# A change to a kernel

A Trainium2 kernel in Tile for eight cores. Each change is traced through the code before it is run; then its result is given, and at the end why.

## The inputs

From the reference program:

~~~python
kernel_name = 'mk_sandwich_d1_jaxref_r4_2e5e98'
~~~

The reference program's inputs, by name, type and shape, before any split over the cores:

~~~text
L0_attn_hidden: bfloat16 [8, 512, 256]
L0_attn_norm1_w: bfloat16 [256]
L0_attn_norm2_w: bfloat16 [256]
L0_attn_g_wq: bfloat16 [256, 256]
L0_attn_g_kv_down: bfloat16 [256, 64]
L0_attn_g_k_up: bfloat16 [64, 64]
L0_attn_g_v_up: bfloat16 [64, 64]
L0_attn_g_wo: bfloat16 [256, 256]
L0_attn_l_wq: bfloat16 [256, 256]
L0_attn_l_wk: bfloat16 [256, 64]
L0_attn_l_wv: bfloat16 [256, 64]
L0_attn_l_wo: bfloat16 [256, 256]
L0_ffn_gate_w: bfloat16 [256, 8]
L0_ffn_w1: bfloat16 [8, 256, 1024]
L0_ffn_w2: bfloat16 [8, 1024, 256]
L0_ffn_w3: bfloat16 [8, 256, 1024]
~~~

## The kernel

This version passes the check below. Parts that the changes do not touch are left out, as marked.

~~~python
from contextlib import ExitStack
import numpy as np
import ml_dtypes
from concourse import mybir
import concourse.bass as bass
from concourse.replica_groups import (
    PhysicalAddress,
    get_dma_mask_from_physical,
    logical_to_physical_core_id,
)
F = mybir.dt.float32
R = mybir.dt.float32r
B = mybir.dt.bfloat16
# ... lines 14 to 19 left out
def _consts():
# ... lines 21 to 29 left out
    tabs = np.zeros((128, 1024), np.float32)
    for li, base in enumerate((1e6, 1e4)):
        inv = (1.0 / np.float32(base) ** (np.arange(0, 16, 2, dtype=np.float32) / np.float32(16))).astype(np.float32)
# ... lines 33 to 38 left out
        tabs[:, 512 * li : 512 * li + 512] = np.tile(tab, (4, 1))
# ... lines 40 to 52 left out
    return f, sel, tabs, m.astype(ml_dtypes.bfloat16)
def kernel(tc, ins, outs):
    nc = tc.nc
    cf, cs_, ctb, cm = _consts()
    cf_d = nc.inline_tensor(cf, name="cst_f")
    csel_d = nc.inline_tensor(cs_, name="cst_s")
    ctab_d = nc.inline_tensor(ctb, name="cst_t")
    cm_d = nc.inline_tensor(cm, name="cst_m")
    I = {k[3:]: v for k, v in ins.items()}
    G, V, S, T = nc.gpsimd, nc.vector, nc.scalar, nc.tensor
    with ExitStack() as es:
        P = es.enter_context(tc.sbuf_pool(name="sb", bufs=1))
# ... lines 65 to 68 left out
        every = D.tile([NCH, 8, 128 * CW, 256], B, name="every", addr_space="Local")
        cc = es.enter_context(tc.collective(replica_groups=[list(range(8))], shared_outs=[every[:]], sems=NCH))
        x = P.tile([128, 4, 256], B, name="x")
        mk = P.tile([128, 1002], B, name="mk")
        w1 = P.tile([128, 8, 2, 1024], B, name="w1")
        w3 = P.tile([128, 8, 2, 1024], B, name="w3")
        w2 = P.tile([128, 8, 8, 256], B, name="w2")
        gw_b = P.tile([128, 2, 8], B, name="gw_b")
        bias = P.tile([128, 4], F, name="bias")
        tmp4 = P.tile([128, 4], F, name="tmp4")
        tmp4b = P.tile([128, 4], F, name="tmp4b")
        h = P.tile([128, 4, 256], F, name="h")
        xn = P.tile([128, 4, 256], F, name="xn")
        xsb = P.tile([128, 4, 256], B, name="xsb")
        posm = P.tile([128, 4, 8], F, name="posm")
        pg = P.tile([128, 2, 4, 8], B, name="pg")
        iop = P.tile([128, 2], F, name="iop")
        scr = D.tile([8, 2, 512], B, name="scr", addr_space="Local")
        yo = P.tile([128, 4, 256], B, name="yo")
        fl = P.tile([128, 8], F, name="fl")
        good = P.tile([128, 8], F, name="good")
        flag = P.tile([1, 1], mybir.dt.int32, name="flag")
        V.memset(bias[:, 0:1], 1e-5)
        V.memset(bias[:, 1:2], 1e-6)
        V.memset(bias[:, 2:3], -4.0)
        V.memset(bias[:, 3:4], 1e-11)
        V.memset(fl[:], 0.0)
        def attention(safe):
            with ExitStack() as ph:
                attention_body(safe, ph)
        def attention_body(safe, ph):
            sfx = "r" if safe else ""
            Q = ph.enter_context(tc.sbuf_pool(name="at" + sfx, bufs=1))
            Q2 = ph.enter_context(tc.sbuf_pool(name="at2" + sfx, bufs=2))
            PS = ph.enter_context(tc.psum_pool(name="ps" + sfx, bufs=1))
# ... lines 104 to 132 stand in the diff
                    nc.sync.dma_start(out=wo_b[32 * g : 32 * g + 32, li], in_=I[nm][64 * g : 64 * g + 64, :].rearrange("(pr r) n -> r pr n", r=32))
            nc.sync.dma_start(out=nw[:, 1, :], in_=I["attn_norm2_w"][:].rearrange("(k p) -> p k", p=128))
            nc.sync.dma_start(out=wq_b[:, 1], in_=I["attn_l_wq"][:, :].rearrange("(k p) n -> p k n", p=128))
            lkv_b = Q.tile([128, 2, 2, 64], B, name="lkv_b")
            nc.sync.dma_start(out=lkv_b[:, 0], in_=I["attn_l_wk"][:, :].rearrange("(k p) n -> p k n", p=128))
            nc.sync.dma_start(out=lkv_b[:, 1], in_=I["attn_l_wv"][:, :].rearrange("(k p) n -> p k n", p=128))
            if not safe:
                nc.sync.dma_start(out=gw_b[:], in_=I["ffn_gate_w"][:, :].rearrange("(k p) e -> p k e", p=128))
                for e in range(8):
# ... lines 142 to 173 stand in the diff
                dr = d[:, :, :, 1].rearrange("p a n (i two) -> p a n i two", two=2)
                sr = src.rearrange("p a n (i two) -> p a n i two", two=2)
                for w in range(2):
                    G.tensor_copy(dr[:, :, :, :, w], sr[:, :, :, :, 1 - w])
            def wq_build(li):
                rotcols(
                    wqc[:, li].rearrange("p t k (g c) -> p t (k g) c", g=4),
                    wq_b[:, li].rearrange("p k (g t d) -> p t (k g) d", g=4, t=4),
                )
# ... lines 183 to 215 stand in the diff
                am = Q.tile([128, 3, 128], F, name="am")
                G.memset(am[:], 0.0)
                for g in range(4):
                    G.memset(am[32 * g : 32 * g + 1, 1], 1.0)
                G.tensor_copy(onerow[:], am[:, 1])
                G.affine_select(out=am[:, 2], in_=am[:, 0], pattern=[[1, 128]], compare_op=ALU.is_ge, fill=-1e30, base=-65, channel_multiplier=-1)
                G.affine_select(out=am[:, 0], in_=am[:, 0], pattern=[[-1, 128]], compare_op=ALU.is_ge, fill=-1e30, base=0, channel_multiplier=1)
                G.affine_select(out=am[:, 1], in_=am[:, 0], pattern=[[1, 128]], compare_op=ALU.is_ge, fill=-1e30, base=63, channel_multiplier=-1)
            def row_maxima(li, qcr, t):
                cols = Q.tile([128, 4, 128], F, name="mxc", tag="mxc")
                V.memset(cols[:], 0.0)
                for i in range(4):
                    for g in range(4):
                        r = slice(32 * g, 32 * g + 32)
                        k0 = 0 if li == 0 else max(0, 128 * i - 128)
                        n = 128 * i + 128 - k0
                        ps = acc()
                        T.matmul(ps[:, 0:n], qcr[r, t, 128 * i : 128 * i + 128], qcr[r, 4, k0 : k0 + n], start=True, stop=True)
                        sm = Q2.tile([128, 512], F, name="sm", tag="sm", bufs=1)
                        if n > 128 and li == 0:
                            V.tensor_copy(sm[:, 0 : n - 128], ps[:, 0 : n - 128])
                        elif n > 128:
                            V.tensor_add(sm[:, 0:128], ps[:, 0:128], am[:, 2])
                        V.tensor_add(sm[:, n - 128 : n], ps[:, n - 128 : n], am[:, li])
                        V.tensor_reduce(out=cols[:, i, 32 * g : 32 * g + 1], in_=sm[:, 0:n], axis=AX.X, op=ALU.max)
                pt = acc()
                for i in range(4):
                    T.transpose(pt[:, 128 * i : 128 * i + 128], cols[:, i], ident)
                negmax = Q.tile([128, 512], R, name="negmax", tag="negmax")
# ... lines 245 to 262 stand in the diff
                kb = acc()
# ... lines 264 to 269 stand in the diff
                def square(t):
# ... lines 271 to 280 stand in the diff
                    rt = Q.tile([32, 512], F, name="rt" + nm)
                    rs = Q.tile([32, 512], R, name="rs" + nm)
                    S.activation(out=rt[:], in_=ss[0:32], func=ACT.Ln, bias=bias[0:32, 1:2])
                    S.activation(out=rs[:], in_=rt[:], func=ACT.Exp, scale=-0.5)
                    return rs
                def bcast(t, rs):
                    bc = acc()
                    T.matmul(bc[:], sel[0:20, t], rs[0:20], start=True, stop=True)
# ... lines 289 to 350 stand in the diff
                segs = ((0,), (1,), (2, 3)) if li == 0 else ((0, 1), (2, 3))
                NS = len(segs)
                nd = {}
                negmax = {}
                def score(t, si, blk, pt):
                    js = segs[si]
                    if safe and si == 0 and blk == 0:
                        negmax[t] = row_maxima(li, qcr, t)
                    sc = big()
                    o = 0
                    for j in js:
                        for b in range(2):
                            r = slice(64 * blk + 32 * b, 64 * blk + 32 * b + 32)
                            T.matmul(sc[:, b, o : o + wid[j]], qcr[r, 4, 128 * j : 128 * j + 128], qcr[r, t, 128 * j : 128 * j + wid[j]], start=True, stop=not safe)
                            if safe:
                                T.matmul(sc[:, b, o : o + wid[j]], onerow[r, :], negmax[t][r, 128 * j : 128 * j + wid[j]], start=False, stop=True)
                        o += wid[j]
                    S.activation(out=pt[:, 2 * blk : 2 * blk + 2, 0:o], in_=sc[:, :, 0:o], **EXP)
                def mask(si, pt):
                    js = segs[si]
                    if li == 0 and len(js) == 1:
                        pm, m = pt[:, :, 0:128], mk[:, 0:128].unsqueeze(1).to_broadcast([128, 4, 128])
                    elif li == 0:
                        pm = pt[:].rearrange("p g (u c) -> p g u c", u=2)[:, :, :, 0:128]
                        m = mk[:, 0:128].unsqueeze(1).unsqueeze(1).to_broadcast([128, 4, 2, 128])
                    elif si == 0:
                        pm = pt[:].rearrange("p g (u c) -> p g u c", u=2)
                        m = mk[:, 128:320].unsqueeze(1).unsqueeze(1).to_broadcast([128, 4, 2, 192])
                    else:
                        pm, m = pt[:, :, 0:320], mk[:, 128:448].unsqueeze(1).to_broadcast([128, 4, 320])
                    V.tensor_mul(pm, pm, m)
                def pv(t, si, pt, i):
                    pr, tt = t // 2, t % 2
                    if (tt, si, i) == (0, 0, 0):
                        nd[pr] = (ndt(), ndt())
                    lo = 16 if tt == 0 else 0
                    o = 0
                    for j in segs[si]:
                        q0, w = 128 * j, wid[j]
                        for g in range(4):
                            lhs = vp[:, li, j, g, lo : lo + 32] if i == 1 else onp[:, lo : lo + 32]
                            T.matmul(nd[pr][i][32 * g : 32 * g + 32, q0 : q0 + w], lhs, pt[:, g, o : o + w], start=(tt, j) == (0, 0), stop=(tt, j) == (1, 3), skip_group_check=True)
                        o += w
                lds = [Q2.tile([128, 512], F, name="ld", tag="ld", bufs=2) for _ in range(2)]
                def guard(pr):
                    if not safe:
                        V.tensor_reduce(out=fl[:, 2 * li + pr : 2 * li + pr + 1], in_=lds[pr][:], axis=AX.X, op=ALU.max, apply_absolute_value=True)
                def finish(pr, c0, c1):
                    den, num = nd[pr]
                    ld = lds[pr]
                    rec = Q2.tile([128, 512], F, name="rec", bufs=1)
                    S.activation(out=ld[:, c0:c1], in_=den[:, c0:c1], func=ACT.Ln)
                    S.activation(out=rec[:, c0:c1], in_=ld[:, c0:c1], func=ACT.Exp, scale=-1.0)
                    V.tensor_mul(at[:, pr, c0:c1], num[:, c0:c1], rec[:, c0:c1])
                LAG = 0 if safe else 2
                steps = [(t, si) for t in range(4) for si in range(NS)]
                pts = {}
                for n in range(len(steps) + LAG):
                    old = steps[n - LAG] if n >= LAG else None
                    if n < len(steps):
                        t, si = steps[n]
                        pt = pts[n] = Q2.tile([128, 4, 512 if li == 0 else 384], B, name="pt", tag="pt", bufs=2 if safe else 4)
                        score(t, si, 0, pt)
                    if old and not safe:
# ... lines 415 to 427 stand in the diff
                            pv(*old, pts[n - LAG], 0)
                        pv(*old, pts[n - LAG], 1)
# ... lines 430 to 475 stand in the diff
                gw = Q.tile([128, 2, 8], R, name="gw")
                G.tensor_copy(gw[:], gw_b[:])
# ... lines 478 to 487 stand in the diff
                    mv, r, n, tm = (lnw[k + which] for k in ("mv", "r", "n", "t"))
                    sl = slice(2 * half, 2 * half + 2)
                    G.tensor_scalar(n[:, sl], mv[:, sl, 0], -1.0, None, ALU.mult)
                    G.tensor_mul(n[:, sl], n[:, sl], r[:, sl])
                    for t in range(2 * half, 2 * half + 2):
                        S.activation(out=xm[:, t], in_=x[:, t], func=ACT.Identity, bias=lnw["n1"][:, t : t + 1])
                def residual_half(half):
                    for t in range(2 * half, 2 * half + 2):
                        V.scalar_tensor_tensor(h[:, t], h[:, t], lnw["r1"][:, t : t + 1], xm[:, t], ALU.mult, ALU.add)
                def norm_half(half):
                    for t in range(2 * half, 2 * half + 2):
                        V.tensor_scalar(xn[:, t], h[:, t], lnw["mv2"][:, t, 0:1], lnw["r2"][:, t : t + 1], ALU.subtract, ALU.mult)
                        G.tensor_copy(xsb[:, t], xn[:, t])
                def trans_half(half):
                    ps = acc()
                    for kt in range(2):
                        for t in range(2):
                            T.transpose(ps[:, 256 * kt + 128 * t : 256 * kt + 128 * t + 128], xn[:, 2 * half + t, 128 * kt : 128 * kt + 128], ident)
                    S.activation(out=xsT[:, half], in_=ps[:].rearrange("p (k c) -> p k c", k=2), func=ACT.Copy)
                def half_done(half):
# ... lines 508 to 514 stand in the diff
                stats_half(h, "2", 1)
                norm_half(0)
                trans_half(0)
                norm_half(1)
                trans_half(1)
                pl = acc()
                for t in range(4):
                    for kt in range(2):
                        T.matmul(pl[:, 8 * t : 8 * t + 8], xsT[:, t // 2, kt, 128 * (t % 2) : 128 * (t % 2) + 128], gw[:, kt], start=kt == 0, stop=kt == 1)
                mx = Q.tile([128, 4, 8], F, name="mx")
                mi = Q.tile([128, 4, 8], mybir.dt.uint32, name="mi")
                lg = Q.tile([128, 4, 8], F, name="lg")
                guard1(1)
                V.tensor_copy(lg[:], pl[:, 0:32].rearrange("p (t e) -> p t e", t=4))
                for t in range(4):
                    V.max(out=mx[:, t], in_=lg[:, t])
                for t in range(4):
                    V.max_index(out=mi[:, t], in_max=mx[:, t], in_values=lg[:, t])
                mif = Q.tile([128, 4, 2], F, name="mif")
                V.tensor_copy(mif[:], mi[:, :, 0:2])
                iota8 = mk[:, 992:1000].unsqueeze(1).to_broadcast([128, 4, 8])
                oh1 = Q.tile([128, 4, 8], F, name="oh1")
                oh2 = Q.tile([128, 4, 8], F, name="oh2")
                V.tensor_tensor(oh1[:], iota8, mif[:, :, 0:1].to_broadcast([128, 4, 8]), ALU.is_equal)
                V.tensor_tensor(oh2[:], iota8, mif[:, :, 1:2].to_broadcast([128, 4, 8]), ALU.is_equal)
                selb = Q.tile([128, 4, 8], B, name="selb")
                V.tensor_add(selb[:], oh1[:], oh2[:])
                pp = acc()
                T.matmul(pp[:, 0:32], mk[:, 448:576], selb[:].rearrange("p t e -> p (t e)"), start=True, stop=False, skip_group_check=True)
                for u in range(3):
                    T.matmul(pp[:, 8 * u + 8 : 32].rearrange("p (t e) -> p t e", e=8), mk[:, 576:704], selb[:, u : u + 1].to_broadcast([128, 3 - u, 8]), start=False, stop=u == 2, skip_group_check=True)
                dl = Q.tile([128, 4, 1], F, name="dl")
                V.tensor_sub(dl[:], mx[:, :, 1:2], mx[:, :, 0:1])
                S.activation(out=dl[:], in_=dl[:], func=ACT.Exp)
                V.scalar_tensor_tensor(posm[:], pp[:, 0:32].rearrange("p (t e) -> p t e", t=4), 1.0, selb[:], ALU.add, ALU.mult)
                g1 = Q.tile([128, 4, 1], F, name="g1")
                G.tensor_scalar(g1[:], dl[:], 1.0, None, ALU.add)
                V.reciprocal(g1[:], g1[:])
                G.tensor_mul(dl[:], dl[:], g1[:])
                G.tensor_mul(oh1[:], oh1[:], g1[:].to_broadcast([128, 4, 8]))
                G.tensor_mul(oh2[:], oh2[:], dl[:].to_broadcast([128, 4, 8]))
                G.tensor_add(pg[:, 1], oh1[:], oh2[:])
        def rsq(out, in_, beps, tmp, scale=1.0):
            S.activation(out=tmp, in_=in_, func=ACT.Ln, bias=beps, scale=scale)
            S.activation(out=out, in_=tmp, func=ACT.Exp, scale=-0.5)
        def raise_flag(W2, PA):
# ... lines 561 to 563 left out
            one = W2.tile([128, 1], F, name="one", bufs=1)
            V.memset(one[:], 1.0)
            ps = PA.tile([128, 257], F, name="yp", tag="m", bufs=2)
            T.matmul(ps[0:1, 0:5], one[:], good[:, 0:5], start=True, stop=True)
            fs = W2.tile([1, 1], F, name="fs", bufs=1)
            V.tensor_reduce(out=fs[:], in_=ps[0:1, 0:5], axis=AX.X, op=ALU.add)
            V.tensor_copy(flag[:], fs[:])
        def experts(safe):
            with ExitStack() as xs:
                experts_body(safe, xs)
        def experts_body(safe, xs):
            sfx = "r" if safe else ""
            W2 = xs.enter_context(tc.sbuf_pool(name="wk" + sfx, bufs=2, reuse_waits="tile"))
            PA = xs.enter_context(tc.psum_pool(name="pa" + sfx, bufs=1))
            oacc = [PA.tile([128, 2, 256], F, name="oacc%d" % i) for i in range(2)]
            CAP = 160
            ib = mk[:, 704:832]
            def combine(ct, yb, first, last):
                for t in range(4):
                    T.matmul(oacc[t // 2][:, t % 2], ct[:, 128 * t : 128 * t + 128], yb[:], start=first and t % 2 == 0, stop=last, skip_group_check=True)
            def window():
                xgs, hts, cts = {}, {}, {}
                rows = W2.tile([128, 8, 2, 512], B, name="rows", bufs=1)
                rowq = W2.tile([128, 2, 2, 512], B, name="rowq", bufs=1)
                def gather(e):
                    oh = W2.tile([128, 4, CAP], B, name="oh", tag="oh", bufs=3)
# ... lines 590 to 592 left out
                    for kt in range(2):
                        for t in range(4):
                            T.matmul(xg[:, kt], xsb[:, t, 128 * kt : 128 * kt + 128], oh[:, t], start=t == 0, stop=t == 3)
                    xgs[e] = W2.tile([128, 2, CAP], B, name="xgb", tag="xgb", bufs=3)
                    S.activation(out=xgs[e][:], in_=xg[:], func=ACT.Copy)
                def spread():
                    G.tensor_copy(pg[:, 0], posm[:])
                    tp = PA.tile([64, 128], B, name="tp", tag="m", bufs=2)
                    T.transpose(tp[:], pg[:].rearrange("p w t e -> p (w t e)"), ib)
                    tps = W2.tile([64, 128], B, name="tps", bufs=1)
                    S.activation(out=tps[:], in_=tp[:], func=ACT.Copy)
                    for w in range(2):
                        nc.sync.dma_start(out=scr[:, w].rearrange("e (t c) -> t e c", t=4), in_=tps[32 * w : 32 * w + 32, :])
                    for e0, e1 in ((0, 1), (1, 4)):
                        nc.sync.dma_start(out=rows[:, e0:e1], in_=scr[e0:e1].rearrange("(a e) w c -> a e w c", a=1).to_broadcast([128, e1 - e0, 2, 512]))
                    for k in range(4):
                        nc.sync.dma_start(
                            out=rowq[32 * k : 32 * k + 32].rearrange("p q w c -> p q (w c)"),
                            in_=scr[:].rearrange("(a q k) w c -> k a q (w c)", a=1, k=4)[k].to_broadcast([32, 2, 1024]),
                        )
                    nc.sync.dma_start(out=rows[:, 4:8], in_=scr[4:8].rearrange("(a e) w c -> a e w c", a=1).to_broadcast([128, 4, 2, 512]))
                def up(e):
                    hT = hts[e] = W2.tile([128, 8, CAP], B, name="hT", tag="hT", bufs=8)
                    for f0 in (0, 3, 6):
                        nf = min(3, 8 - f0)
                        pa = PA.tile([128, 3, CAP], F, name="pa", tag="pa", bufs=2)
                        pb = PA.tile([128, 3, CAP], F, name="pb", tag="pb", bufs=2)
                        for dst, w in ((pa, w1), (pb, w3)):
                            for f in range(nf):
                                for kt in range(2):
                                    c0 = 128 * (f0 + f)
                                    T.matmul(dst[:, f], w[:, e, kt, c0 : c0 + 128], xgs[e][:, kt], start=kt == 0, stop=kt == 1)
                        sa = W2.tile([128, 3, CAP], B, name="sa")
                        S.activation(out=sa[:, 0:nf], in_=pa[:, 0:nf], func=ACT.Silu)
                        V.tensor_mul(hT[:, f0 : f0 + nf], sa[:, 0:nf], pb[:, 0:nf])
                def gated(row, col):
                    ct = W2.tile([128, 512], B, name="ct", tag="ct", bufs=3)
                    V.scalar_tensor_tensor(ct[:], row[:, 0], iop[:, col : col + 1], row[:, 1], ALU.is_equal, ALU.mult)
                    return ct
                def down(e):
                    ct = gated(rows[:, e], 0)
                    yp = PA.tile([128, 256], F, name="yp", tag="m", bufs=2)
                    for f in range(8):
                        T.matmul(yp[:], hts[e][:, f, 0:128], w2[:, e, f], start=f == 0, stop=f == 7)
                    yb = W2.tile([128, 256], B, name="yb")
                    S.activation(out=yb[:], in_=yp[:], func=ACT.Copy)
                    return ct, yb
                def down_rest(q):
                    ct = gated(rowq[:, q], 1)
                    yp = PA.tile([128, 256], F, name="yp", tag="m", bufs=2)
                    for f in range(8):
                        for k in range(4):
                            T.matmul(yp[32 * k : 32 * k + 32, :], hts[4 * q + k][:, f, 128:160], w2[:, 4 * q + k, f], start=f == 0, stop=f == 7, skip_group_check=True)
                    yb = W2.tile([128, 256], B, name="yb")
                    S.activation(out=yb[:], in_=yp[:], func=ACT.Copy)
# ... lines 648 to 653 left out
                for e in range(8):
# ... lines 655 to 658 left out
                    if e == 6:
                        tc.keep_in_program_order(S.preload_act_table_set("natural_log_exp_and_others"))
                    if todo:
                        combine(*todo.pop(0), e == 1 and not safe, False)
                    todo.append(down(e))
                    if e == 2 and not safe:
                        raise_flag(W2, PA)
                    if e in (4, 7):
                        todo.append(down_rest(e // 5))
                while todo:
                    a = todo.pop(0)
                    combine(*a, False, not todo and not safe)
            tc.keep_in_program_order(S.preload_act_table_set("silu_and_others"))
            if not safe:
                with tc.manual_schedule(engines={mybir.EngineType.PE}):
                    window()
            else:
                zt = W2.tile([128, 512], B, name="zt", bufs=1)
                V.memset(zt[:], 0.0)
                for i in range(2):
                    T.matmul(oacc[i][:].rearrange("p t d -> p (t d)"), zt[:, 0:128], zt[:], start=True, stop=False, skip_group_check=True)
# ... lines 680 to 685 left out
            for c in range(2):
                sl = slice(2 * c, 2 * c + 2)
                for t in range(2 * c, 2 * c + 2):
                    st = W2.tile([128, V.BN_STATS_DIM], F, name="bnst")
# ... lines 690 to 693 left out
            for c in range(2):
                sl = slice(2 * c, 2 * c + 2)
# ... lines 696 to 705 left out
        for arm in tc.SwitchCoreId([mybir.EngineType.Pool]):
            r = arm.logical % 8
            node = arm.pa.node_id
            dst = logical_to_physical_core_id(arm.logical - r, node)
            pa = PhysicalAddress.from_phys(dst, node_id=node)
# ... lines 711 to 733 left out
~~~

## The check

Each version is built for the chip and then run in the instruction-level simulator with its race detector on. The run must end, and the outputs must be finite and agree with the reference within bounds. A version can fail by a data race, a semaphore race, a deadlock, NaN or inf, wrong values, a read of memory that it has not written, or a refusal by the build. The simulator fills memory that was never written with NaN and refuses most reads of bytes that still belong to an earlier tile. Tile gives a tile its slot at its first write; tiles of one tag take their slots in the order in which the code first writes them, while other ready work may be reordered; a deadlock over slots is found when the kernel is built.

## Change 1, to the kernel above

~~~diff
--- before.py
+++ after.py
@@ -104,29 +104,36 @@
             big = lambda: PS.tile([128, 2, 512], F, name="big", tag="big", bufs=2)
             acc = lambda: PS.tile([128, 512], F, name="acc", tag="acc", bufs=2)
             ndt = lambda: PS.tile([128, 512], F, name="nd", tag="nd", bufs=2)
+            wm = Q.tile([128, 128], B, name="wm")
+            V.memset(wm[:], 0.5)
+            identF = Q.tile([128, 128], F, name="identF")
+            ib0 = Q.tile([128, 128], B, name="ib0")
+            G.memset(identF[:], 0.0)
+            G.affine_select(out=identF[:], in_=identF[:], pattern=[[-1, 128]], compare_op=ALU.not_equal, fill=1.0, base=0, channel_multiplier=1)
+            G.tensor_copy(ib0[:], identF[:])
             S.preload_act_table_set("natural_log_exp_and_others")
             xv = I["attn_hidden"][0].rearrange("(t p) d -> p t d", p=128)
             if not safe:
                 nc.sync.dma_start(out=x[:, 0:2], in_=xv[:, 0:2])
                 S.dma_start(out=x[:, 2:4], in_=xv[:, 2:4])
-            wq_b = Q.tile([128, 2, 2, 256], B, name="wq_b")
-            nc.sync.dma_start(out=wq_b[:, 0], in_=I["attn_g_wq"][:, :].rearrange("(k p) n -> p k n", p=128))
-            cs = Q.tile([128, 512], R, name="cs")
-            G.dma_start(out=cs[:], in_=cf_d[:, :])
             kvd_b = Q.tile([128, 2, 64], B, name="kvd_b")
             nc.sync.dma_start(out=kvd_b[:], in_=I["attn_g_kv_down"][:, :].rearrange("(k p) n -> p k n", p=128))
-            nw = Q.tile([128, 2, 2], B, name="nw")
-            nc.sync.dma_start(out=nw[:, 0, :], in_=I["attn_norm1_w"][:].rearrange("(k p) -> p k", p=128))
+            wq_b = Q.tile([128, 2, 2, 256], B, name="wq_b")
+            S.dma_start(out=wq_b[:, 0], in_=I["attn_g_wq"][:, :].rearrange("(k p) n -> p k n", p=128))
             up_b = Q.tile([64, 2, 64], B, name="up_b")
             nc.sync.dma_start(out=up_b[:, 0, :], in_=I["attn_g_k_up"][:, :])
             nc.sync.dma_start(out=up_b[:, 1, :], in_=I["attn_g_v_up"][:, :])
+            nw = Q.tile([128, 2, 2], B, name="nw")
+            nc.sync.dma_start(out=nw[:, 0, :], in_=I["attn_norm1_w"][:].rearrange("(k p) -> p k", p=128))
+            cs = Q.tile([128, 384], R, name="cs")
+            G.dma_start(out=cs[:], in_=cf_d[:, 128:512])
             tabs = Q.tile([128, 2, 512], F, name="tabs")
             S.dma_start(out=tabs[:, 0], in_=ctab_d[:, 0:512])
             sel = Q.tile([32, 5, 128], R, name="sel")
             G.dma_start(out=sel[:], in_=csel_d[:, :].rearrange("p (t c) -> p t c", t=5))
             if not safe:
                 S.dma_start(out=mk[:], in_=cm_d[:, :])
-            S.dma_start(out=tabs[:, 1], in_=ctab_d[:, 512:1024])
+            nc.sync.dma_start(out=tabs[:, 1], in_=ctab_d[:, 512:1024])
             wo_b = Q.tile([128, 2, 2, 256], B, name="wo_b")
             for li, nm in enumerate(("attn_g_wo", "attn_l_wo")):
                 for g in range(4):
@@ -142,32 +149,28 @@
                     nc.sync.dma_start(out=w1[:, e], in_=I["ffn_w1"][e].rearrange("(k p) f -> p k f", p=128))
                     nc.sync.dma_start(out=w3[:, e], in_=I["ffn_w3"][e].rearrange("(k p) f -> p k f", p=128))
                     nc.sync.dma_start(out=w2[:, e], in_=I["ffn_w2"][e].rearrange("(k p) d -> p k d", p=128))
-            wm = Q.tile([128, 128], B, name="wm")
-            V.memset(wm[:], 0.5)
+            ident = identF[:]
+            zsum = cs[:, 0:256]
+            psm = cs[:, 256:384]
+            nwf = Q.tile([128, 2, 2], F, name="nwf")
+            wqc = Q.tile([128, 2, 4, 2, 128], R, name="wqc")
+            kupv = Q.tile([64, 256], R, name="kupv")
+            kvdT = Q.tile([64, 256], R, name="kvdT")
+            wkv = Q.tile([128, 2, 256], R, name="wkv")
+            wkc = Q.tile([128, 2, 128], R, name="wkc")
+            wv = Q.tile([128, 2, 64], R, name="wv")
+            wo = Q.tile([128, 2, 2, 256], R, name="wo")
+            vp = Q.tile([128, 2, 4, 4, 48], B, name="vp")
+            onp = Q.tile([128, 48], B, name="onp")
+            V.memset(vp[:], 0.0)
+            V.memset(onp[:], 0.0)
+            V.memset(onp[:, 16:32], 1.0)
+            G.tensor_copy(kupv[:, 192:256], vp[0:64, 0, 0, 0:2, 0:32])
             def warm(n):
                 if not safe:
                     ps = acc()
                     for _ in range(n):
                         T.matmul(ps[:], wm[:], wm[:].unsqueeze(1).to_broadcast([128, 4, 128]), start=True, stop=True)
-            ident = cs[:, 0:128].bitcast(F)
-            zsum = cs[:, 128:384]
-            psm = cs[:, 384:512]
-            nwf = Q.tile([128, 2, 2], F, name="nwf")
-            wqc = Q.tile([128, 2, 4, 2, 128], R, name="wqc")
-            kvd = Q.tile([128, 2, 128], R, name="kvd")
-            kupc = Q.tile([64, 128], R, name="kupc")
-            vup = Q.tile([64, 64], R, name="vup")
-            wkc = Q.tile([128, 2, 128], R, name="wkc")
-            wv = Q.tile([128, 2, 64], R, name="wv")
-            wo = Q.tile([128, 2, 2, 256], R, name="wo")
-            zz = Q.tile([128, 2, 64], F, name="zz")
-            vp = Q.tile([128, 2, 4, 4, 48], B, name="vp")
-            onp = Q.tile([128, 48], B, name="onp")
-            G.memset(zz[:], 0.0)
-            G.memset(vp[:], 0.0)
-            G.memset(onp[:], 0.0)
-            G.memset(onp[:, 16:32], 1.0)
-            G.tensor_copy(kvd[:, :, 64:128], zz[:])
             def rotcols(dst, src):
                 d = dst.rearrange("p a n (h c) -> p a n h c", h=2)
                 G.tensor_copy(d[:, :, :, 0], src)
@@ -183,33 +186,37 @@
             def v4(ap):
                 return ap.rearrange("p (a g c) -> p a g c", a=1, g=4)
             epsI = Q.tile([128, 128], R, name="epsI")
-            G.tensor_scalar(epsI[:], cs[:, 0:128].bitcast(F), 1e-6, None, ALU.mult)
+            G.tensor_scalar(epsI[:], identF[:], 1e-6, None, ALU.mult)
+            rotcols(v4(kupv[:, 0:128]), v4(up_b[:, 0]))
+            G.tensor_copy(kupv[:, 128:192], up_b[:, 1])
+            G.tensor_copy(nwf[:, 0], nw[:, 0])
             wq_build(0)
-            G.tensor_copy(kvd[:, :, 0:64], kvd_b[:])
-            G.tensor_copy(nwf[:, 0], nw[:, 0])
-            rotcols(v4(kupc[:]), v4(up_b[:, 0]))
-            G.tensor_copy(vup[:], up_b[:, 1])
-            G.tensor_copy(wo[:, 0], wo_b[:, 0])
-            def ln_stats(src, nm):
-                mv = Q.tile([128, 4, 2], F, name=nm + "_mv")
-                for t in range(4):
-                    st = Q2.tile([128, V.BN_STATS_DIM], F, name="bnst")
-                    V.bn_stats(out=st[:], in_=src[:, t, :])
-                    V.bn_aggr(out=mv[:, t, :], in_=st[:])
-                return mv
-            mv = ln_stats(x, "ln0")
+            mv = Q.tile([128, 4, 2], F, name="ln0_mv")
+            nm = Q.tile([128, 4], F, name="nm")
             eb = Q.tile([128, 4], F, name="eb")
             ebr = Q.tile([128, 4, 128], R, name="ebr")
             rv = Q.tile([128, 4], F, name="rv")
             rstd = Q.tile([128, 4], F, name="rstd0")
-            for t in range(4):
-                V.tensor_scalar(xn[:, t], x[:, t], mv[:, t, 0:1], None, ALU.subtract)
+            def pair_stats(out, ins):
+                sts = [Q2.tile([128, V.BN_STATS_DIM], F, name="bnst%d" % i, tag="bnst%d" % i) for i in range(len(ins))]
+                for st, a in zip(sts, ins):
+                    V.bn_stats(out=st[:], in_=a)
+                for st, o in zip(sts, out):
+                    V.bn_aggr(out=o, in_=st[:])
+            for half in range(2):
+                ts = (2 * half, 2 * half + 1)
+                pair_stats([mv[:, t, :] for t in ts], [x[:, t, :] for t in ts])
+                V.tensor_scalar(nm[:, ts[0] : ts[1] + 1], mv[:, ts[0] : ts[1] + 1, 0], -1.0, None, ALU.mult)
+                V.tensor_scalar(xn[:, ts[0]], x[:, ts[0]], mv[:, ts[0], 0:1], None, ALU.subtract)
+                S.activation(out=xn[:, ts[1]], in_=x[:, ts[1]], func=ACT.Identity, bias=nm[:, ts[1] : ts[1] + 1])
             G.tensor_scalar(eb[:], mv[:, :, 1], 1.0 + 1e-6, 1e-11, ALU.mult, ALU.add)
             G.tensor_copy(ebr[:], eb[:].unsqueeze(2).to_broadcast([128, 4, 128]))
-            rsq(rv[:], mv[:, :, 1], bias[:, 3:4], tmp4b[:], 1.0 + 1e-6)
-            rsq(rstd[:], mv[:, :, 1], bias[:, 0:1], tmp4[:])
-            for t in range(4):
-                G.tensor_scalar(h[:, t], xn[:, t], rstd[:, t : t + 1], None, ALU.mult)
+            G.tensor_copy(wo[:, 0], wo_b[:, 0])
+            def late_setup():
+                rsq(rv[:], mv[:, :, 1], bias[:, 3:4], tmp4b[:], 1.0 + 1e-6)
+                rsq(rstd[:], mv[:, :, 1], bias[:, 0:1], tmp4[:])
+                for t in range(4):
+                    G.tensor_scalar(h[:, t], xn[:, t], rstd[:, t : t + 1], None, ALU.mult)
             onerow = am = None
             if safe:
                 onerow = Q.tile([128, 128], R, name="onerow")
@@ -245,18 +252,32 @@
                 V.tensor_scalar(negmax[:], pt[:], -1.0, None, ALU.mult)
                 return negmax
             EXP = dict(func=ACT.Exp, bias=0.0 if safe else bias[:, 2:3], scale=0.25)
-            def layer(li, src, h, after_xt=None, done=None):
-                xt = Q.tile([128, 2, 512], R, name="xt", tag="xt")
-                if li == 0:
-                    warm(11)
-                pst = [acc(), acc()]
-                for t in range(4):
-                    for kt in range(2):
-                        T.transpose(pst[kt][:, 128 * t : 128 * t + 128], src[:, t, 128 * kt : 128 * kt + 128], ident)
-                S.activation(out=xt[:, 0], in_=pst[0][:], func=ACT.Copy, scale=nwf[:, li, 0:1])
-                if after_xt:
-                    after_xt()
-                V.tensor_scalar(xt[:, 1], pst[1][:], nwf[:, li, 1:2], None, ALU.mult)
+            def fold_kv():
+                pk = acc()
+                for kt in range(2):
+                    T.matmul(pk[0:64, 128 * kt : 128 * kt + 128], kvd_b[:, kt], ib0[:], start=True, stop=True)
+                S.activation(out=kvdT[:], in_=pk[0:64, 0:256], func=ACT.Copy)
+                return acc
+            def fold_kv2():
+                pw = acc()
+                for kt in range(2):
+                    T.matmul(pw[:, 256 * kt : 256 * kt + 256], kvdT[:, 128 * kt : 128 * kt + 128], kupv[:], start=True, stop=True)
+                S.activation(out=wkv[:].rearrange("p k c -> p (k c)"), in_=pw[:], func=ACT.Copy)
+            def xt_half(li, xt, src, half):
+                one = li == 1 and half == 0
+                pa = acc() if half == 0 else ndt()
+                pb = pa if one else acc() if half == 0 else ndt()
+                ob = 256 if one else 0
+                for t2 in range(2):
+                    for kt, (p, o) in enumerate(((pa, 0), (pb, ob))):
+                        T.transpose(p[:, o + 128 * t2 : o + 128 * t2 + 128], src[:, 2 * half + t2, 128 * kt : 128 * kt + 128], ident)
+                c = slice(256 * half, 256 * half + 256)
+                S.activation(out=xt[:, 0, c], in_=pa[:, 0:256], func=ACT.Copy, scale=nwf[:, li, 0:1])
+                if one:
+                    S.activation(out=xt[:, 1, c], in_=pb[:, ob : ob + 256], func=ACT.Copy, scale=nwf[:, li, 1:2])
+                else:
+                    V.tensor_scalar(xt[:, 1, c], pb[:, 0:256], nwf[:, li, 1:2], None, ALU.mult)
+            def layer(li, xt, h, tail):
                 tab = tabs[:, li]
                 qcr = Q.tile([128, 5, 512], R, name="qc", tag="qc")
                 qc = qcr[:].bitcast(F)
@@ -264,6 +285,7 @@
                 misc = big()
                 q23 = big()
                 qb = [ndt()[:], ndt()[:], q23[:, 0], q23[:, 1]]
+                wk_, wv_ = (wkv[:, :, 0:128], wkv[:, :, 128:192]) if li == 0 else (wkc[:], wv[:])
                 def qproj(t):
                     for kt in range(2):
                         T.matmul(qb[t], wqc[:, li, t, kt], xt[:, kt], start=kt == 0, stop=kt == 1)
@@ -271,10 +293,10 @@
                     sq = Q2.tile([128, 512], R, name="sq", tag="sq", bufs=3)
                     S.activation(out=sq[:], in_=kb[:] if t == 4 else qb[t], func=ACT.Square)
                     return sq
-                def meansq(dst, t, sq, first, last):
-                    if first:
-                        for u in range(4):
-                            T.matmul(dst[:, 128 * u : 128 * u + 128], ebr[:, u], epsI[:], start=u == 0, stop=False, skip_group_check=True)
+                def epssq(dst):
+                    for u in range(4):
+                        T.matmul(dst[:, 128 * u : 128 * u + 128], ebr[:, u], epsI[:], start=u == 0, stop=False, skip_group_check=True)
+                def meansq(dst, t, sq, last):
                     off = 128 - 4 * t
                     T.matmul(dst, zsum[:, off : off + 128], sq[:], start=False, stop=last, skip_group_check=True)
                 def rsqrt_rows(ss, nm):
@@ -289,62 +311,52 @@
                     return bc
                 def rope(t):
                     V.tensor_mul(qcr[:, t], qb[t], tab)
-                psl = latT = None
-                if li == 0:
-                    psl = acc()
-                    for kt in range(2):
-                        T.matmul(psl[:], kvd[:, kt], xt[:, kt], start=kt == 0, stop=kt == 1)
-                    latT = Q.tile([64, 512], R, name="latT")
-                    S.activation(out=latT[:], in_=psl[0:64], func=ACT.Copy)
-                    qproj(0)
-                    T.matmul(kb[:], kupc[:], latT[:], start=True, stop=True)
-                else:
-                    for kt in range(2):
-                        T.matmul(kb[:], wkc[:, kt], xt[:, kt], start=kt == 0, stop=kt == 1)
-                    qproj(0)
+                for kt in range(2):
+                    T.matmul(kb[:], wk_[:, kt], xt[:, kt], start=kt == 0, stop=kt == 1)
+                qproj(0)
                 qproj(1)
                 kc = Q2.tile([128, 512], R, name="kc", bufs=1)
-                sq0 = [(0, square(0))]
+                sq4 = square(4)
                 V.tensor_mul(kc[:], kb[:], tab)
-                sq0.append((4, square(4)))
+                sq0 = square(0)
                 rope(0)
-                sq0.append((1, square(1)))
+                ssa, psv = misc[:, 0], misc[:, 1]
+                epssq(ssa)
+                meansq(ssa, 4, sq4, False)
+                meansq(ssa, 0, sq0, True)
                 kr = acc()
                 T.matmul(kr[:], psm, kc[:], start=True, stop=True)
+                rsa = rsqrt_rows(ssa, "a")
+                V.tensor_copy(qcr[:, 4], kr[:])
                 qproj(2)
-                ssa = misc[:, 0]
-                for n, (t, sq) in enumerate(sq0):
-                    meansq(ssa, t, sq, n == 0, n == 2)
-                rsa = rsqrt_rows(ssa, "a")
-                if li == 1:
-                    guard0(1)
+                qproj(3)
+                sq2 = [(1, square(1))]
+                rope(1)
+                for t in range(4):
+                    for kt in range(2):
+                        T.matmul(psv[:, 64 * t : 64 * t + 64], xt[:, kt, 128 * t : 128 * t + 128], wv_[:, kt], start=kt == 0, stop=kt == 1)
+                if li == 0:
+                    late_setup()
+                else:
                     rsq(rv[:], ss1[:], bias[:, 1:2], tmp4[:])
-                V.tensor_copy(qcr[:, 4], kr[:])
-                qproj(3)
-                sq2 = [(2, square(2)), (3, square(3))]
-                psv = misc[:, 1]
-                for t in range(4):
-                    if li == 0:
-                        T.matmul(psv[:, 64 * t : 64 * t + 64], latT[:, 128 * t : 128 * t + 128], vup[:], start=True, stop=True)
-                    else:
-                        for kt in range(2):
-                            T.matmul(psv[:, 64 * t : 64 * t + 64], xt[:, kt, 128 * t : 128 * t + 128], wv[:, kt], start=kt == 0, stop=kt == 1)
+                sq2 += [(2, square(2)), (3, square(3))]
+                bcs = [bcast(t, rsa) for t in (4, 0)]
+                V.tensor_mul(qcr[:, 4, 0:256], qc[:, 4, 0:256], bcs[0][:, 0:256])
+                V.tensor_mul(qcr[:, 0], qc[:, 0], bcs[1][:])
+                V.tensor_mul(qcr[:, 4, 256:512], qc[:, 4, 256:512], bcs[0][:, 256:512])
                 V.tensor_tensor(vp[:, li, :, :, 16:32], psv[:, 0:256].rearrange("p (t g d) -> p t g d", t=4, g=4), rv[:].unsqueeze(2).unsqueeze(3).to_broadcast([128, 4, 4, 16]), ALU.mult)
-                for t in (4, 0):
-                    bc = bcast(t, rsa)
-                    V.tensor_mul(qcr[:, t], qc[:, t], bc[:])
-                rope(1)
                 rope(2)
                 rope(3)
                 ssb = None
                 rsb = None
                 if safe:
                     ssb = acc()
-                    for m_, (t_, sq) in enumerate(sq2):
-                        meansq(ssb[:], t_, sq, m_ == 0, m_ == 1)
+                    epssq(ssb[:])
+                    for t_, sq in sq2:
+                        meansq(ssb[:], t_, sq, t_ == 3)
                     rsb = rsqrt_rows(ssb, "b")
                     for t in (1, 2, 3):
-                        bc = bcast(t, rsa if t == 1 else rsb)
+                        bc = bcast(t, rsb)
                         V.tensor_mul(qcr[:, t], qc[:, t], bc[:])
                 at = Q.tile([128, 2, 512], R, name="at", tag="at")
                 wid = (512, 384, 256, 128) if li == 0 else (192, 192, 192, 128)
@@ -415,13 +427,14 @@
                         pv(*old, pts[n - LAG], 0)
                     if n == 0 and not safe:
                         ssb = acc()
-                        for m_, (t_, sq) in enumerate(sq2):
-                            meansq(ssb[:], t_, sq, m_ == 0, m_ == 1)
+                        epssq(ssb[:])
+                        for t_, sq in sq2:
+                            meansq(ssb[:], t_, sq, t_ == 3)
                     if n < len(steps):
                         score(t, si, 1, pt)
                         mask(si, pt)
-                    if n == 0 and not safe:
-                        bc = bcast(1, rsa)
+                    if n == 1 and not safe:
+                        bc = bcast(1, rsb)
                         V.tensor_mul(qcr[:, 1], qc[:, 1], bc[:])
                     if old:
                         if safe:
@@ -430,46 +443,60 @@
                         if old == (1, NS - 1):
                             finish(0, 0, 512)
                             guard(0)
+                        if old == (3, NS - 2):
+                            finish(1, 0, 256)
                     if n == 0 and not safe:
                         rsb = rsqrt_rows(ssb, "b")
-                    warm(1 + li)
                     if n < len(steps) and t in (1, 2) and si == 0 and not safe:
                         bc = bcast(t + 1, rsb)
                         V.tensor_mul(qcr[:, t + 1], qc[:, t + 1], bc[:])
-                pos = []
-                for half in range(2):
-                    finish(1, 256 * half, 256 * half + 256)
+                def project(half):
                     po = acc()
-                    if half == 0:
-                        for _ in range(0 if safe else 4):
-                            T.matmul(po[:], wm[:], wm[:].unsqueeze(1).to_broadcast([128, 4, 128]), start=True, stop=True, skip_group_check=True)
-                    pos.append(po)
                     for t2 in range(2):
                         t = 2 * half + t2
                         for pr in range(2):
                             T.matmul(po[:, 256 * t2 : 256 * t2 + 256], at[:, pr, 128 * t : 128 * t + 128], wo[:, li, pr], start=pr == 0, stop=pr == 1)
-                for half in range(2):
-                    V.tensor_add(h[:, 2 * half : 2 * half + 2], h[:, 2 * half : 2 * half + 2], pos[half][:].rearrange("p (t d) -> p t d", t=2))
-                    if done:
-                        done(half)
+                    sl = slice(2 * half, 2 * half + 2)
+                    V.tensor_add(h[:, sl], h[:, sl], po[:].rearrange("p (t d) -> p t d", t=2))
+                project(0)
+                finish(1, 256, 512)
+                tail(0)
+                if li == 0:
+                    guard(1)
+                project(1)
+                tail(1)
                 return guard
             ENG = {mybir.EngineType.PE, mybir.EngineType.Activation, mybir.EngineType.DVE}
             with tc.manual_schedule(engines=ENG):
-                guard0 = layer(0, xn, h)
+                warm(8)
+                xt0 = Q.tile([128, 2, 512], R, name="xt", tag="xt")
+                fold_kv()
+                xt_half(0, xt0, xn, 0)
+                fold_kv2()
+                xt_half(0, xt0, xn, 1)
+                nxt = {}
+                ss1 = Q.tile([128, 4], F, name="ss1")
+                sqj = Q.tile([128, 256], B, name="sqj")
+                eb1 = Q.tile([128, 4], F, name="eb1")
+                def to_layer1(half):
+                    if half == 0:
+                        nxt["xt"] = Q.tile([128, 2, 512], R, name="xt", tag="xt")
+                    xt_half(1, nxt["xt"], h, half)
+                    sl = slice(2 * half, 2 * half + 2)
+                    for t in range(2 * half, 2 * half + 2):
+                        if half == 0:
+                            S.activation(out=sqj[:], in_=h[:, t], func=ACT.Square, scale=1.0 / 16.0, accum_out=ss1[:, t : t + 1])
+                        else:
+                            V.scalar_tensor_tensor(sqj[:], h[:, t], 1.0 / 256.0, h[:, t], ALU.mult, ALU.mult, accum_out=ss1[:, t : t + 1])
+                    G.tensor_scalar(eb1[:, sl], ss1[:, sl], 1e-6, None, ALU.add)
+                    G.tensor_copy(ebr[:, sl], eb1[:, sl].unsqueeze(2).to_broadcast([128, 2, 128]))
+                layer(0, xt0, h, to_layer1)
                 wq_build(1)
                 for kt in range(2):
                     rotcols(v4(wkc[:, kt]), v4(lkv_b[:, 0, kt]))
                 G.tensor_copy(wv[:], lkv_b[:, 1])
                 G.tensor_copy(nwf[:, 1], nw[:, 1])
                 G.tensor_copy(wo[:, 1], wo_b[:, 1])
-                ss1 = Q.tile([128, 4], F, name="ss1")
-                sqj = Q.tile([128, 256], B, name="sqj")
-                eb1 = Q.tile([128, 4], F, name="eb1")
-                def stats():
-                    for t in range(4):
-                        V.scalar_tensor_tensor(sqj[:], h[:, t], 1.0 / 256.0, h[:, t], ALU.mult, ALU.mult, accum_out=ss1[:, t : t + 1])
-                    G.tensor_scalar(eb1[:], ss1[:], 1e-6, None, ALU.add)
-                    G.tensor_copy(ebr[:], eb1[:].unsqueeze(2).to_broadcast([128, 4, 128]))
                 lnw = {k: Q.tile([128, 4, 2] if k[:2] == "mv" else [128, 4], F, name="ln" + k) for k in ("mv1", "mv2", "r1", "r2", "n1", "n2", "t1", "t2")}
                 xm = Q.tile([128, 4, 256], F, name="xm", tag="qc")
                 xsT = Q.tile([128, 2, 2, 256], R, name="xsT", tag="xt")
@@ -478,10 +505,8 @@
                 def stats_half(src, which, half):
                     mv, r, n, tm = (lnw[k + which] for k in ("mv", "r", "n", "t"))
                     sl = slice(2 * half, 2 * half + 2)
-                    for t in range(2 * half, 2 * half + 2):
-                        st = Q2.tile([128, V.BN_STATS_DIM], F, name="bnst")
-                        V.bn_stats(out=st[:], in_=src[:, t, :])
-                        V.bn_aggr(out=mv[:, t, :], in_=st[:])
+                    ts = (2 * half, 2 * half + 1)
+                    pair_stats([mv[:, t, :] for t in ts], [src[:, t, :] for t in ts])
                     S.activation(out=tm[:, sl], in_=mv[:, sl, 1], func=ACT.Ln, bias=bias[:, 0:1])
                     S.activation(out=r[:, sl], in_=tm[:, sl], func=ACT.Exp, scale=-0.5)
                 def shift_half(which, half):
@@ -508,7 +533,7 @@
                     stats_half(h, "1", half)
                     shift_half("1", half)
                 G.tensor_copy(iop[:], mk[:, 1000:1002])
-                guard1 = layer(1, h, h, stats, done=half_done)
+                guard1 = layer(1, nxt["xt"], h, half_done)
                 residual_half(0)
                 stats_half(h, "2", 0)
                 residual_half(1)
~~~

### Trace

1. Diff hunks in order.
- Hunk 104: adds `wm`, `identF`, `ib0`; moves loads between queues; `cs` shrinks to 384 columns.
- Hunk 142: adds `kupv`, `kvdT`, `wkv`; drops `kvd`, `kupc`, `vup`, `zz`; `zsum`, `psm` shift by 128.
- Hunk 183: `epsI` from `identF`; `kupv` fill; `pair_stats`; `nm`; xn split over V and S; `late_setup`.
- Hunk 245: `fold_kv`, `fold_kv2`, `xt_half` on tags acc and nd; `layer` takes a ready `xt` and a `tail`.
- Hunks 264 to 289: `epssq` split from `meansq`; folded K and V weights; new order of squares, ropes, broadcasts.
- Hunks 415 to 430: row 1 moves to `ssb`/`rsb`; early `finish(1, 0, 256)`; `project`; `tail(0)`, `tail(1)`; `to_layer1`; `guard` in layer 0.
- Hunks 478 and 508: `pair_stats`; `layer(1, nxt["xt"], h, half_done)`.

2. Identity and constants. `G.memset(identF[:], 0.0)`, then `affine_select` with `not_equal`, base 0, multiplier 1, pattern -1: p - j is zero only on the diagonal, which takes fill 1.0. `cf_d[:, 128:512]` makes old columns 128:384 the new 0:256 and old 384:512 the new 256:384. `zsum` and `psm` match that. The load into float32r stays on GpSimd, where the Trainium skill (DMA page) allows a cast. This closes.

3. Folding. `T.matmul(pk[0:64, ...], kvd_b[:, kt], ib0[:])` gives the 64 x 128 transpose of each half. `kvdT[:, 128 * kt ...]` against `kupv` gives kvd @ [k_up rotated, v_up, 0], 256 columns per kt, 512 in all, one bank. `kupv` columns 0:128 come from `rotcols`, 128:192 from `up_b[:, 1]`, 192:256 from zeroed `vp`. All 256 columns have a writer before `fold_kv2`.
The last copy has an out view of [64, 64] and an in view of [64, 2, 32]: 64 elements per partition on both sides. Whether the builder wants equal ranks is not shown, so this stays a small refusal risk.

4. Are acc slots (2) able to deadlock at the start? warm a0; pk a1, read by S; `xt_half(0, ..., 0)` a2 and a3, read by S and V; pw a4 waits for the S read of a2, issued earlier; half 1 uses two nd tiles; kb a5 waits for the V read of a3. Each release precedes the request in every engine's order. `qb` takes nd slots 2 and 3, after the S and V reads of half 1. No cycle.

5. Layer body slots. kr, bc4, bc0 follow kb. bc4 needs kb freed by `square(4)` and the `kc` multiply, both earlier. bc0 needs kr freed by `V.tensor_copy(qcr[:, 4], kr[:])`, earlier. `sq` has 3 buffers: 4, 0, 1, then 2 needs 4 freed and 3 needs 0 freed, both consumed by `ssa`. Row 1 is now summed in `ssb`, and `bcast(1, rsb)` at n == 1 comes after `rsqrt_rows(ssb, "b")` at n == 0 and before t = 1 scores (n = 3 in layer 0, n = 2 in layer 1). This closes.

6. Is `finish(1, 0, 256)` too early? Layer 0: NS - 2 = 1, so j = 0 and j = 1 are in; j = 2 starts at column 256. Layer 1: seg 0 holds j = 0, 1, and j = 2 again starts at 256. Columns 0:256 are final for both den and num. The later matmuls into the same bank are serialised with the reads by the dependency tracker within one tile. `guard(1)` runs after both halves of `ld` are written. This closes.

7. `to_layer1`: who writes what `xt_half(1, ...)` reads? The call is made inside `layer(0, xt0, h, to_layer1)` through `tail(0)` and `tail(1)`. It executes `S.activation(out=xt[:, 0, c], in_=pa[:, 0:256], func=ACT.Copy, scale=nwf[:, li, 0:1])` with li = 1, so the operand is `nwf[:, 1, 0:1]`; the half-0 path also reads `nwf[:, 1, 1:2]`.
Writers of `nwf`: `G.tensor_copy(nwf[:, 0], nw[:, 0])` in the setup covers index 0 only. Index 1 is written by `G.tensor_copy(nwf[:, 1], nw[:, 1])`, which stands after the line `layer(0, xt0, h, to_layer1)`. In the earlier version the layer-1 transposes ran inside `layer(1, ...)`, after that copy; the change moves the read ahead of the copy.

8. Could scheduling rescue it? Dependencies follow the order in which the code issues accesses. The read comes first, so the later copy is a write after read and must wait for it. No free reordering can put the copy ahead. The DMA into `nw[:, 1, :]` is early, but that is the bf16 `nw`, not `nwf`. The printed attention code holds no other write of `nwf`.

9. What do those bytes hold? `nwf` is one tile with a slot taken at the write of index 0; index 1 is 8 bytes per partition inside it. On the first call the pool "at" is being used for the first time, with one buffer per tag, so no printed earlier tile has had these bytes, and memory never written is NaN. Half 0: scale NaN gives `xt[:, 0, 0:256]` and `xt[:, 1, 0:256]` all NaN. Half 1: S and V do the same with columns 256:512. Then kb, all qb, scores and psv of layer 1 are NaN, and h after it.

10. Remaining places. `ss1` uses scale 1/16 then Square, giving h²/256, matching the V half. `ebr[:, sl]` is rewritten after layer 0's `ssb`, a tracked write after read. `nxt["xt"]` reuses the single xt slot after layer 0's last read. `wqc[:, 1]`, `wkc`, `wv`, `wo[:, 1]` are first read inside `layer(1, ...)`, after their copies. So only `nwf[:, 1]` was moved across its writer.

11. Weighing. The `nwf[:, 1]` read before its write is certain on every schedule and reached on the first pass. The bytes lie inside the kernel's own live tile, so a stale-owner refusal is the less natural form; the NaN fill makes layer 1's input NaN at once, and that is expected to show as non-finite values. An unwritten-read report is the second possibility, and the rank difference of step 3 a distant third. The forecast is a failure by NaN.

Verdict before the run: it produces NaN or inf (chance of passing: 4 in 100).

### Result

The version read memory that it had not written, or went out of bounds.

~~~text
concourse.bass_interp.WorkerFailure: Worker process crashed during simulation: 1 (exit code 1), 2 (exit code 1), 3 (exit code 1), 4 (exit code 1), 5 (exit code 1), 6 (exit code 1), 7 (exit code 1), 8 (exit code 1)
Worker 1 raised RuntimeError: Attempt to read data for sbuf tensor nwf_207 (id: 37) accessed memory that's uninitialized
(The other workers' errors are in this exception's `raised`, and on stderr.)
~~~

## Trying a fix

Step 7 found this fault. The message's `nwf_207` is the tile `nwf`, and the uninitialized bytes are its index 1, read by `xt_half(1, ...)` inside layer 0; 207 and id 37 are only the builder's numbering. All 8 workers stop because all run it.

~~~diff
--- before.py
+++ after.py
@@ -491,4 +491,5 @@
                     G.tensor_scalar(eb1[:, sl], ss1[:, sl], 1e-6, None, ALU.add)
                     G.tensor_copy(ebr[:, sl], eb1[:, sl].unsqueeze(2).to_broadcast([128, 2, 128]))
+                G.tensor_copy(nwf[:, 1], nw[:, 1])
                 layer(0, xt0, h, to_layer1)
                 wq_build(1)
@@ -496,5 +497,4 @@
                     rotcols(v4(wkc[:, kt]), v4(lkv_b[:, 0, kt]))
                 G.tensor_copy(wv[:], lkv_b[:, 1])
-                G.tensor_copy(nwf[:, 1], nw[:, 1])
                 G.tensor_copy(wo[:, 1], wo_b[:, 1])
                 lnw = {k: Q.tile([128, 4, 2] if k[:2] == "mv" else [128, 4], F, name="ln" + k) for k in ("mv1", "mv2", "r1", "r2", "n1", "n2", "t1", "t2")}
~~~

The copy now precedes `layer(0, xt0, h, to_layer1)`, so both tail calls read index 1 as a tracked read after write. Its source comes from a load issued earlier, and it needs no slot, so no wait cycle arises. No space is added. `wqc[:, 1]`, `wkc`, `wv` and `wo[:, 1]` still precede their first readers. The remaining risk is a second fault behind the first, in layer 1 or the tight PSUM slots; a pass is likely. Chance of passing: 88 in 100.

The patched version passed the check.

The run confirms the cause and the moved copy; the patched version was not run on a chip. The patch cures the fault and keeps every part of the change, but the copy now comes before the GpSimd work issued inside layer 0. Beside `G.tensor_copy(nwf[:, 0], nw[:, 0])` would serve too. The first cause's "All 8 workers stop because all run it" is an inference: only worker 1's error is printed.

## Why change 1 failed

The deciding rule is Tile's tracking: dependencies follow the order in which the code issues accesses, so a write issued after a read can only wait for that read and never supply it. Before the change, the transposes of layer 1 ran inside the later `layer(1, ...)`, and the copy stood ahead of that call.

A chip would be harmed too (not run). The Trainium skill's ScalarE page says ACTIVATE applies `func(scale * in + bias)`, so layer 1 would be scaled by whatever the bytes held.

The trace in hindsight. Steps 7 and 8 hold and decided the case; the outcome named was wrong.

Steps 9 and 11 slipped: the fault was "expected to show as non-finite values", but the simulator refused the read itself, before any NaN could spread. Step 11 ranked that report only second.

Step 4 says "`qb` takes nd slots 2 and 3". With `bufs=2` there are just two slots, and `qb` reuses them for the third and fourth tiles of tag nd. Its conclusion stands.

Step 3's doubt over equal ranks is settled: the patched version keeps that copy and passed.

To carry over. When a change calls the next layer's first stage from inside the previous layer, list every per-layer operand that stage reads and check that its writer is issued before the call, since Tile takes dependencies from issue order.
